# A change to a kernel

A Trainium2 kernel in raw Bass for eight cores. Each change is traced through the code before it is run; then its result is given, and at the end why.

## The kernel

This version passes the check below. Parts that the changes do not touch are left out, as marked.

~~~python
from contextlib import ExitStack
import concourse.bass as bass
from concourse import mybir
F32 = mybir.dt.float32
BF16 = mybir.dt.bfloat16
ALU = mybir.AluOpType
ACT = mybir.ActivationFunctionType
AX_X = mybir.AxisListType.X
D = H = W = 64
C = 32
G = 16
PAIR = 2
# ... lines 13 to 15 left out
OP = OWN // PAIR
PARTS = 2
PART_PAIRS = OP // PARTS
M = 16
KH = 2 * M
KHP = M + 1
KW = M
M3 = 32
# ... lines 24 to 26 left out
ROW = W * C
# ... lines 28 to 35 left out
    def sb(self, name, shape, dt=F32):
        return self.ctx.enter_context(self.nc.sbuf_tensor(f"{self.tag}_{name}", shape, dt, side=self.side))
    def ps(self, name, cols=512):
        return self.ctx.enter_context(self.nc.psum_tensor(f"{self.tag}_{name}", [128, cols], F32))
    def sem(self, name):
        return self.ctx.enter_context(self.nc.semaphore(f"{self.tag}_{name}"))
# ... lines 42 to 73 left out
        ins = dve.bn_stats(st.bn[:, g, :], x[:, g * 128:g * 128 + 128])
# ... lines 75 to 105 left out
        ins = pe.matmul(st.pv[:, d2 * 32:d2 * 32 + 32], st.var[:, d2, :],
                        st.sq[:, :, :].rearrange("p g c -> p (g c)"), start=True, stop=True)
# ... lines 108 to 132 left out
class Layer0:
    QUARTER = NP // 4
# ... lines 135 to 139 left out
        pl = Places(nc, ctx, "L0")
# ... lines 141 to 152 left out
    def read_back(self, eng, spectra_dram, lo, hi, cut=0, cuts=1):
# ... lines 154 to 156 left out
        rows = PAIR * (hi - lo)
        at, many = 0, 2 * rows
        eng.dma_start(self.modes[4 * at + quarter:4 * (at + many - 1) + quarter + 1:4, cut * width:(cut + 1) * width],
                      spectra_dram[quarter].rearrange("r d h k f -> (r d) (h k f)")
                      [at:at + many, cut * width:(cut + 1) * width]).then_inc(self.modes_in, 16)
        self.read += 1
    def read_few(self, eng, spectra_dram, lo, hi, ri, first, last, sem):
# ... lines 164 to 166 left out
        at = ri * D // 4 + PAIR * (lo % self.QUARTER)
        start = 4 * at + quarter
        dst = self.modes[start:start + 4 * (many - 1) + 1:4, :].rearrange("p (a f) -> p a f", a=4)
        src = spectra_dram[quarter].rearrange("r d h k f -> (r d) (h k f)")[at:at + many].rearrange("p (a f) -> p a f", a=4)
        eng.dma_start(dst[:, :, first * 256:last * 256], src[:, :, first * 256:last * 256]).then_inc(sem, 16)
    def place(self, half):
        if half < self.FIRST:
            return half, None, 1
        turn, slot = divmod(half - self.FIRST, self.RING)
# ... lines 176 to 187 left out
def phase_forward(nc, x, consts, spectra_dram, l0):
    with ExitStack() as ctx:
        pl = Places(nc, ctx, "A")
        BUFS = 5
        last, (once, turned) = l0.w_buf[l0.EARLY], l0.once
        X = [once[:, 0:ROW], once[:, ROW:2 * ROW], last[:, 0:ROW], last[:, ROW:2 * ROW], pl.sb("x4", [128, ROW])[:]]
        XN = [turned[:, p * ROW:(p + 1) * ROW] for p in range(2)]
        rows = [pl.sb(f"rows{p}", [128, G, 2, PAIR * KHP]) for p in range(2)]
# ... lines 196 to 206 left out
        s_h, s_rows, s_w, s_z = pl.sem("h"), pl.sem("rows"), pl.sem("w"), pl.sem("z")
# ... lines 208 to 212 left out
        PIECE_AT = {2 + 7 * i // 4: divmod(i, l0.PIECES) for i in range(l0.EARLY * l0.PIECES)}
        READ_AT = {hi + 4 + cut: (hi - l0.QUARTER, hi, cut) for hi in (8, 16, 24) for cut in range(4)}
        def store(eng, n, signs):
            p, (quarter, at) = n % ZBUFS, divmod(n, l0.QUARTER)
            eng.wait_ge(s_z, 2 * (n + 1))
            for sign in signs:
                for ri in range(2):
                    lo = sign * 64 + ri * 32
                    dst = spectra_dram[quarter, ri, at * PAIR:(at + 1) * PAIR, :, :, sign * 128:sign * 128 + 128]
# ... lines 222 to 271 left out
        def _(act):
            def keep_rows(n, b):
# ... lines 274 to 277 left out
                act.activation(rows[n % 2][:, lo:hi].rearrange("p g r n -> p (g r n)"),
                               P_h[b][:, 0:(hi - lo) * 2 * PAIR * KHP], ACT.Copy).then_inc(s_rows, 1)
# ... lines 280 to 375 left out
        def _(pe):
# ... lines 377 to 401 left out
            def over_w(n):
# ... lines 403 to 405 left out
                for half in range(2):
                    for ri in range(2):
                        ins = pe.matmul(P_z[n % 2][half][:, 0:8 * PAIR * KHP], fw[:, ri, :],
                                        rows[n % 2][:, half * 8:half * 8 + 8, ri], start=(ri == 0), stop=(ri == 1))
# ... lines 410 to 422 left out
def phase_depth(nc, l0, keep, spectra_dram, images_dram):
    with ExitStack() as ctx:
        pl = Places(nc, ctx, "B")
        TILES, HALVES = 2 * KW, 4 * KW
        READS = l0.read
        T = pl.sb("t", [128, KH, C])
        SZ = [pl.sb(f"sz{p}", [128, 4, 8, 4, 2, 8]) for p in range(2)]
        cross = pl.sb("cross", [128, 128, 8])
        R = [pl.sb(f"r{p}", [128, 4, 2, C]) for p in range(2)]
        Y = [(pl, Places(nc, ctx, "B", side="right"))[p].sb(f"y{p}", [128, 2, 4, 4, C]) for p in range(2)]
# ... lines 433 to 444 left out
        def store_images(eng, g, groups):
            eng.wait_ge(s_y, 8 * g + 8)
            for kg in groups:
                eng.dma_start(dst[g, kg], Y[g % 2][kg * 32:kg * 32 + 2 * OWN].rearrange("p h k w o -> p h k (w o)")
                              ).then_inc(y_out[g % 2], 16)
        def operands(eng, copy, share, kw):
# ... lines 451 to 455 left out
            for k4 in (share, 2 + share):
                for rq in range(4):
                    role, q = divmod(rq, 2)
# ... lines 459 to 462 left out
        def _(sp):
# ... lines 464 to 468 left out
            for u in range(l0.FIRST, HALVES):
                before = l0.place(u)[1]
                sp.wait_ge(s_mm, before + 1)
# ... lines 472 to 474 left out
                if before > l0.RING:
# ... lines 476 to 493 left out
        def _(act):
            def copy(dst, src):
                return act.activation(dst, src, ACT.Copy)
            def keep_rows(t):
                kw, hh = divmod(t, 2)
# ... lines 499 to 543 left out
        def _(pe):
# ... lines 545 to 554 left out
            def products(t, half):
                u = 2 * t + half
                kw, hh = divmod(t, 2)
# ... lines 558 to 564 left out
                for k2 in range(2):
                    for s in range(2):
                        at = k2 * 512 + s * 256
                        for kg in range(4):
                            ins = pe.matmul(P_m[half][kg * 32:kg * 32 + 32, at:at + 256],
                                            SZ[kw % 2][:, 2 * half + k2, hh * 4 + kg, 2 * s:2 * s + 2]
                                            .rearrange("p r q b -> p (r q b)"), w[:, k2, kg, s],
                                            start=True, stop=True, tile_position=(0, kg * 32))
# ... lines 573 to 590 left out
class LayerConstants:
    KG = KNOTS // 4
    def __init__(self, nc, ctx, while_made, consts, params):
        pl, tmp = Places(nc, ctx, "K", side="right"), Places(nc, while_made, "M", side="right")
        KG = self.KG
# ... lines 596 to 601 left out
        self.SG = pl.sb("sg", [128, 16, (H + 2) * PAIR], BF16)
        self.WC = pl.sb("wc", [128, 3, 6, C], BF16)
# ... lines 604 to 607 left out
        self.CA, self.CB = pl.sb("ca", [128, KG, C]), pl.sb("cb", [128, KG, C])
# ... lines 609 to 611 left out
        self.BT, self.pick = tmp.sb("bt", [128, C]), tmp.sb("pick", [128, C])
        self.both = tmp.sb("both", [128, G])
        self.bias4 = tmp.sb("bias4", [128, 4 * C])
        self.wsp = tmp.sb("wsp", [128, BASES])
        self.w4, self.wsum = tmp.sb("w4", [128, 4 * 9, C]), tmp.sb("wsum", [128, 9 * C])
# ... lines 617 to 622 left out
    def loads(self):
        grid, spline_w, conv_w, conv_b = self.params
        jobs = [(self.gk[:], grid.rearrange("(o k) -> o k", o=1).broadcast_to([128, KNOTS]), self.s_param),
                (self.bias4[:], conv_b.rearrange("m c -> (m c)").rearrange("(o k) -> o k", o=1).broadcast_to([128, 4 * C]),
                 self.s_param)]
        jobs.append((self.w4[0:C], conv_w.rearrange("m a b c o -> c (m a b) o"), self.s_taps))
        for g in range(4):
            jobs.append((self.wsp[g * C:g * C + C], spline_w, self.s_param))
        for dst, name in ((self.gh, "gh0"), (self.gw, "gw0"), (self.fh, "fh3"), (self.fw, "fw3"), (self.ident, "ident"),
                          (self.gavg, "gavg"), (self.gsum, "gsum"), (self.avg, "avg"), (self.var, "var"), (self.dc, "dc3")):
            jobs.append((dst[:], self.consts[name], self.s_const))
        return jobs
    def spread_taps(self, eng):
        eng.wait_ge(self.s_taps, 16)
        for g in range(1, 4):
            eng.dma_start(self.w4[g * C:g * C + C], self.w4[0:C]).then_inc(self.s_param, 16)
# ... lines 639 to 641 left out
    def make(self, dve, tile):
# ... lines 643 to 647 left out
        elif tile == 13:
            self.conv_bias(dve)
        elif tile == 17:
            self.knot_products(dve)
        elif tile == 20:
            self.spline_pieces(dve)
        elif tile == 23:
            self.spline_middle(dve)
        elif tile == 26:
# ... lines 657 to 661 left out
    def conv_taps(self, dve):
# ... lines 663 to 667 left out
        for g in range(4):
            rows = slice(g * C, g * C + C)
            for dw in range(3):
                ins = dve.tensor_copy(self.WC[rows, :, g + 2 - dw, :], taps[rows, :, dw, :])
# ... lines 672 to 674 left out
    def own_channel(self, dve, to):
        for g in range(4):
            rows = slice(g * C, g * C + C)
            self.link(dve, dve.tensor_tensor(self.pick[rows], self.BT[rows], self.ident[rows, rows], ALU.mult))
# ... lines 679 to 714 left out
    def spline_weights(self, dve):
        mid = self.gk[:, MID:MID + 1]
        for k in range(4):
            rows, knots = slice(k * C, k * C + C), slice(k * self.KG, (k + 1) * self.KG)
            self.link(dve, dve.tensor_scalar(self.rel[rows], self.gk[rows, knots], mid[rows], None, ALU.subtract))
            self.link(dve, dve.tensor_scalar(self.far[rows], self.rel[rows], -1.0 if k < 2 else 1.0, None, ALU.mult))
            for g in range(self.KG):
                knot = k * self.KG + g
                self.link(dve, dve.tensor_scalar(self.CB[rows, g], self.ident[rows, rows], self.coef[rows, knot:knot + 1],
                                                 1.0 if k < 2 else -1.0, ALU.mult, ALU.mult))
                self.link(dve, dve.tensor_scalar(self.CA[rows, g], self.ident[rows, rows], self.coef[rows, knot:knot + 1],
                                                 self.far[rows, g:g + 1], ALU.mult, ALU.mult))
        self.link(dve, dve.tensor_scalar(self.low[:], self.rel[:], 0.0, None, ALU.min))
        self.link(dve, dve.tensor_scalar(self.high[:], self.rel[:], 0.0, None, ALU.max))
        self.link(dve, dve.tensor_scalar(self.shut[:], self.rel[:], -1.0, None, ALU.mult))
def phase_images(nc, x, keep, conv3_w, images_dram, spectra3_dram, mixed_dram, out):
    with ExitStack() as ctx:
        pl = Places(nc, ctx, "C")
        KG = keep.KG
        gh, gw, fh, fw, ident, gavg, gsum = keep.gh, keep.gw, keep.fh, keep.fw, keep.ident, keep.gavg, keep.gsum
        SG, WC, CA, CB, apart = keep.SG, keep.WC, keep.CA, keep.CB, keep.apart
        low, high, shut, dc = keep.low, keep.high, keep.shut, keep.dc
# ... lines 737 to 744 stand in the diff
        QK = [pl.sb(f"square{b}", [128, ROW])[:] for b in range(4)]
        X3 = [pl.sb(f"x3{i}", [128, ROW]) for i in range(OP)]
        hw = pl.sb("rows", [128, 4 * 512])
        Z = [pl.sb(f"z{p}", [128, G, PAIR * M3]) for p in range(2)]
        PA = [pl.ps(f"pa{k}") for k in range(3)]
        PB = [pl.ps(f"pb{k}") for k in range(2)]
        PF, PU = pl.ps("pf"), pl.ps("pu")
        P_s = pl.ps("pstat")
        st = RowStats(pl, P_s, keep.avg, keep.var)
        bn1 = pl.sb("bn1", [128, PAIR, 12])
        ms1 = pl.sb("ms1", [128, PAIR])
        vr1 = pl.sb("vr1", [128, PAIR])
# ... lines 757 to 772 left out
        ring = pl.sem("ring")
        free = [pl.sem(f"free{k}") for k in range(2)]
# ... lines 775 to 779 left out
        s_dev1, s_middle, s_lines = pl.sem("dev1s"), pl.sem("middles"), pl.sem("lines")
        first_in, first_pool = [[pl.sem(f"{name}{b}") for b in range(4)] for name in ("first_in", "first_pool")]
        sp_in, pool_in = [pl.sem(f"sp_in{h}") for h in range(2)], [pl.sem(f"pool_in{h}") for h in range(2)]
        s_w, s_q = pl.sem("ws"), pl.sem("qs")
        s_sum, s_sumu, s_ub = pl.sem("sums"), pl.sem("sums_u"), pl.sem("ubs")
        s_x2, s_pm2, s_mean2, s_sg, s_bar = pl.sem("x2s"), pl.sem("pm2s"), pl.sem("mean2s"), pl.sem("sgs"), pl.sem("bars")
        s_t = pl.sem("turned_back")
        s_cv = pl.sem("cv")
        s_x3 = pl.sem("x3s")
        xv = x.rearrange("(n d) h w c -> n h d (w c)", d=PAIR)
        outv = out.rearrange("(n d) h w c -> n h d (w c)", d=PAIR)
        TURNS, GROUPS = M3 // 4, M3 // 8
# ... lines 792 to 798 stand in the diff
        H3, BK = [[PB[0], PB[1]], [PU, P_s]], [*PA, PF]
        gw3 = pl.sb("gw3", [128, 128])
        s_h3, s_ai3, s_ai3_dve = pl.sem("h3"), pl.sem("ai3"), pl.sem("ai3_dve")
        w3_in = [pl.sem(f"w3_in{e}") for e in range(2)]
        xd_in = [pl.sem(f"xd_in{u}") for u in range(GROUPS)]
# ... lines 804 to 813 stand in the diff
        def last(i):
            return i == OP - 1
        def end(i):
            return i >= OP - 2
        assert OP == 4
        TAKEN = [("back0", 0, 2), ("turn", 0, 4), ("back0", 1, 2), ("turn", 1, 4)]
        for i in range(OP):
            if not end(i):
                TAKEN.append(("back0", i + 2, 2))
            if not first(i):
                TAKEN.append(("rows3", i - 1, 4))
# ... lines 825 to 842 stand in the diff
        def block_use(kind, i, b):
            return 4 * BLOCKS.index((kind, i)) + b
        def block_bank(kind, i, b):
            return PA[block_use(kind, i, b) % 3]
        def block_free(eng, kind, i, b):
            before = block_use(kind, i, b) - 3
            if before >= 0:
                (was, n), c = BLOCKS[before // 4], before % 4
                eng.wait_ge(s_x1 if was == "x1" else s_x3, 4 * n + c + 1)
        def squared(eng, i, n):
            eng.wait_ge(s_q, TILES * i + n + 1)
        def clamped(eng, i, half):
            eng.wait_ge(s_w, TILES * i + TILES // 2 * (half + 1))
        def copied(eng, i, b):
# ... lines 857 to 859 left out
            elif b % 2 == 0:
                eng.wait_ge(sp_in[b // 2], 16 * ON_SP * i)
                eng.wait_ge(pool_in[b // 2], 16 * (16 - ON_SP) * i)
        def copies(eng, i, lo, hi, at, cols, sem):
            for k, w4 in [divmod(n, 4) for n in range(lo, hi)]:
                eng.dma_start(TT[k * C:k * C + C, w4, at:at + cols], XT[i % 3][w4 * C:w4 * C + C, at:at + cols]
                              ).then_inc(sem, 16)
        def load_images(eng, i, images):
            for d2 in images:
                eng.dma_start(IM[i % 2][d2 * 64:d2 * 64 + 64], images_dram[i * PAIR + d2].rearrange("r k f -> (r k) f")
                              ).then_inc(im_in[i % 2], 16)
        def store_z(eng, i, p, channels):
            for l in range(2):
                k, before, use = bank_of("spectra3", i, l)
                eng.wait_ge(free[k], before + 1)
            for c2 in channels:
                for ri in range(2):
                    lo = c2 * 64 + ri * 32
                    at = i % PART_PAIRS * PAIR * M3
                    eng.dma_start(spectra3_dram[i // PART_PAIRS, :, :, c2, ri, at:at + PAIR * M3],
                                  Z[p][lo:lo + 32]).then_inc(z_out[p], 16)
        def load_spectra3(eng, e, u, turns, bands):
            for p in range(2):
                eng.wait_ge(z_out[p], 64 * (e + 1))
# ... lines 884 to 898 stand in the diff
            at = i % PART_PAIRS * PAIR
            for d2 in images:
                for ri in range(2):
                    eng.dma_start(IM3[i][d2 * 64 + ri * 32:d2 * 64 + ri * 32 + 32].rearrange("p (k n) -> p k n", k=4),
                                  mixed_dram[i // PART_PAIRS, :, :, ri, at + d2]).then_inc(im3_in[i], 16)
        def rows3_part(i, b2, d2):
            return AI3[i % 2][:, 8 * b2:8 * b2 + 8].rearrange("q g (h d) -> q (g h) d", d=PAIR)[:, :, d2]
        def rows3_kept(eng, i, b2):
            done = 4 * i + 2 * b2 + 2
            if i > PART_PAIRS:
                done -= 2
            elif i == PART_PAIRS:
# ... lines 911 to 913 left out
        def store_out(eng, i):
            eng.wait_ge(s_y3, 4 * i + 4)
            eng.dma_start(outv[i], Y3[i]).then_inc(y3_out, 16)
        @block.sync
        def _(sp):
            def load(i):
                if later(i):
                    sp.wait_ge(ring, bank_of("turn", i - 2, 3)[2])
# ... lines 922 to 928 left out
            def load_weights3(e):
                clamped(sp, OP - 1, e)
                sp.dma_start(TT[:, :, e * 1024:e * 1024 + 1024],
                             conv3_w[e * TURNS // 2:(e + 1) * TURNS // 2].rearrange("t p f -> p t f")).then_inc(w3_in[e], 16)
# ... lines 933 to 950 left out
            sp.dma_start(gw3[:], keep.consts["gw3"]).then_inc(table3_in, 16)
            load_weights3(0)
            sp.wait_ge(s_clear, 3)
            load_spectra3(sp, 0, 0, 6, range(4))
            load_weights3(1)
            sp.wait_ge(s_clear, 4)
            load_spectra3(sp, 0, 3, 2, range(4))
            store_z(sp, 2, 0, (0, 1))
            store_mixed(sp, 0, range(4))
            sp.wait_ge(s_sum, TILES * OP)
            load_mixed(sp, 0, (0, 1))
# ... lines 962 to 968 stand in the diff
            load_mixed(sp, 3, (0, 1))
            for i in range(1, OP):
                store_out(sp, i)
            sp.wait_ge(y3_out, 16 * OP)
        @block.gpsimd
        def _(pool):
            pool.memset(st.mhalf[:, :, :], -0.5).then_inc(st.s_mh, 1)
            pool.wait_ge(st.s_mh, 1)
            def channel_root(i):
                pool.wait_ge(s_ve1, i + 1)
                if not first(i):
# ... lines 980 to 986 left out
            def clear(u):
                if u < 2:
                    pool.wait_ge(ring, bank_of("turn", OP - 2 + u, 3)[2])
                elif u == 2:
                    pool.wait_ge(s_t, 4 * (OP - 1))
                    pool.wait_ge(s_sg, 2 * OP - 2)
# ... lines 993 to 999 left out
            for i in range(OP):
                if not last(i):
# ... lines 1002 to 1010 left out
        def _(act):
            def rows_back(i):
                for l in range(2):
                    k, before, use = bank_of("back0", i, l)
                    act.wait_ge(ring, use)
                    if l == 0 and not first(i):
                        act.wait_ge(s_y, 4 * i)
                    act.activation(AI[:, :, :, l], PB[k][:, :].rearrange("q (g h) -> q g h", g=8),
                                   ACT.Copy).then_inc(free[k], 1)
            def turned(i, blocks):
                for b in blocks:
                    k, before, use = bank_of("turn", i, b)
                    act.wait_ge(ring, use)
                    if b == 0 and i >= 3:
                        act.wait_ge(s_t, 4 * (i - 2))
                        act.wait_ge(s_sg, 2 * i - 4)
                    act.activation(XT[i % 3][:, b * 512:b * 512 + 512], PB[k][:, :], ACT.Copy).then_inc(free[k], 1)
            def rows3(i, parts):
                for l in parts:
                    k, before, use = bank_of("rows3", i, l)
                    act.wait_ge(ring, use)
                    if l == 0 and not first(i):
                        act.wait_ge(ring, bank_of("spectra3", i - 1, 1)[2])
                    act.activation(hw[:, l * 512:l * 512 + 512], PB[k][:, :], ACT.Copy).then_inc(free[k], 1)
            def after_conv(i, blocks):
                for b in blocks:
                    act.wait_ge(s_cv, 4 * i + b + 1)
                    act.activation(X3[i][:].rearrange("q (c w) -> q w c", w=W)[:, 16 * b:16 * b + 16],
                                   block_bank("x3", i, b)[:, :].rearrange("q (w c) -> q w c", c=C), ACT.Copy).then_inc(s_x3, 1)
            def square(i, n):
                if n >= 4 or not first(i):
# ... lines 1042 to 1060 stand in the diff
                    if b2 == 0 and i >= 2:
                        act.wait_ge(s_py3, 4 * (i - 1))
                    for d2 in range(1 if i == PART_PAIRS else PAIR):
                        act.activation(rows3_part(i, b2, d2), H3[b2][d2][:, :], ACT.Copy).then_inc(s_ai3, 1)
            load_images(act, 0, (1,))
            rows_back(0)
            turned(0, (0, 1, 2, 3))
            rows_back(1)
            act.wait_ge(s_tn, 2)
            copies(act, 0, 6, 11, 0, 512, first_in[0])
            turned(1, (0, 1, 2, 3))
            for i in range(OP):
                for n in range(TILES):
                    square(i, n)
                    if n == 3 and not end(i):
                        rows_back(i + 2)
                    if n in (5, 6, 7) and not first(i):
                        after_conv(i - 1, {5: (0,), 6: (1, 2), 7: (3,)}[n])
                    if n in (9, 10) and not first(i):
                        rows3(i - 1, {9: (0, 1), 10: (2, 3)}[n])
                    if n == 11 and not end(i):
# ... lines 1082 to 1098 stand in the diff
            for i in range(PART_PAIRS, OP):
                rows3_back(i)
        @block.vector
        def _(dve):
            def add_x1(i, blocks):
                if blocks[0] == 0:
                    dve.wait_ge(x_in[i % 2], 16 * (i // 2 + 1))
                xg = X[i % 2].rearrange("q (w o g) -> q g w o", o=4, g=8)
                for b in blocks:
                    dve.wait_ge(s_y, 4 * i + b + 1)
                    part = xg[:, 2 * b:2 * b + 2]
                    dve.tensor_tensor(part, block_bank("x1", i, b)[:, :].rearrange("q (g w o) -> q g w o", g=2, o=4), part,
                                      ALU.add).then_inc(s_x1, 1)
            def normalise(i):
                xi = XT[i % 3].rearrange("q (w h d) -> q d w h", h=H, d=PAIR)
                for half in range(2):
                    for b in (2 * half, 2 * half + 1):
                        k, before, use = bank_of("turn", i, b)
                        dve.wait_ge(free[k], before + 1)
# ... lines 1118 to 1123 left out
            def deviations(i):
# ... lines 1125 to 1131 left out
                dve.scalar_tensor_tensor(dd1[:], dv1[:], float(H * W // 16), dv1[:], ALU.mult,
# ... lines 1133 to 1140 left out
            def scale_in(i):
# ... lines 1142 to 1147 left out
                xi = XT[i % 3].rearrange("q (w h d) -> q d w h", h=H, d=PAIR)
# ... lines 1149 to 1153 left out
            def spectra(i):
# ... lines 1155 to 1161 left out
                for l in range(2):
                    k, before, use = bank_of("spectra3", i, l)
                    dve.wait_ge(ring, use)
                    dve.tensor_tensor(Z[p][:, l * 8:l * 8 + 8].rearrange("q g (d h) -> q g d h", d=PAIR),
                                      PB[k][:, :].rearrange("q (g d h) -> q g d h", g=8, d=PAIR),
                                      st.rstd[p][:, :, l * 8:l * 8 + 8].rearrange("q d g -> q g d").unsqueeze(3)
                                      .broadcast_to([128, 8, PAIR, M3]), ALU.mult).then_inc(free[k], 1)
# ... lines 1169 to 1176 left out
            def add_spline(i, b):
# ... lines 1178 to 1180 left out
                xi = XT[i % 3][:, b * 512:b * 512 + 512].rearrange("q (w h d) -> q d w h", h=H, d=PAIR)
                ui, fi = [t[:, :].rearrange("q (w h d) -> q d w h", h=H, d=PAIR) for t in (PU, PF)]
                ub = UB[:].rearrange("q d (w h) -> q d w h", h=H)
# ... lines 1184 to 1192 left out
            def signs(i):
# ... lines 1194 to 1200 left out
                for d2 in range(PAIR):
                    dve.tensor_scalar(SG[:, :, PAIR:PAIR + PAIR * H].rearrange("q w (h d) -> q d w h", d=PAIR)[:, d2],
                                      XT[i % 3].rearrange("q (w h d) -> q d w h", h=H, d=PAIR)[:, d2],
                                      bar[:, d2:d2 + 1], 0.5, ALU.is_ge, ALU.subtract).then_inc(s_sg, 1)
# ... lines 1205 to 1215 left out
            for i in range(OP):
                if not first(i):
                    add_spline(i - 1, 3)
                if not last(i):
# ... lines 1220 to 1222 left out
                if not last(i):
# ... lines 1224 to 1227 left out
                if not last(i):
# ... lines 1229 to 1231 left out
                if not last(i):
# ... lines 1233 to 1247 left out
                    add_x1(i + 2, (3,))
                add_spline(i, 2)
                if not first(i):
                    row_stats_end(dve, st, i - 1, (i - 1) % 2)
                if not last(i):
                    for n in range(3):
                        clamp(i + 1, n)
                if not first(i):
                    spectra(i - 1)
            add_spline(OP - 1, 3)
            signs(OP - 1)
            back_stats(OP - 1)
# ... lines 1260 to 1266 stand in the diff
                    dve.wait_ge(s_y3, 4 * (i - 1))
                if i == PART_PAIRS:
                    dve.wait_ge(s_py3, 4 * (i - 1))
                    for b2 in range(2):
                        dve.wait_ge(s_h3, 4 * i + 2 * b2 + 2)
                        dve.tensor_copy(rows3_part(i, b2, 1), H3[b2][1][:, :]).then_inc(s_ai3_dve, 1)
                for b in range(4):
                    dve.wait_ge(s_py3, 4 * i + b + 1)
                    dve.tensor_tensor(yg[:, 4 * b:4 * b + 4],
                                      BK[b][:, :].rearrange("q (g w o) -> q g w o", g=4, o=2),
                                      xg[:, 4 * b:4 * b + 4], ALU.add).then_inc(s_y3, 1)
        @block.tensor
        def _(pe):
            def back0(i):
                pe.wait_ge(im_in[i % 2], 32 * (i // 2 + 1))
                for l in range(2):
                    k, before, use = bank_of("back0", i, l)
                    if before:
                        pe.wait_ge(free[k], before)
                for g in range(8):
                    for ri in range(2):
                        for d2 in range(PAIR):
                            rows = slice(d2 * 64, d2 * 64 + 64)
                            ins = pe.matmul(PB[d2][ri * 64:ri * 64 + 64, g * 64:g * 64 + 64], IM[i % 2][rows, g::8],
                                            gh[rows, ri * 64:ri * 64 + 64], start=True, stop=True,
                                            tile_position=(d2 * 64, ri * 64))
                            if g == 7 and ri == 1:
                                ins.then_inc(ring, 1)
            def back0_w(i, blocks):
                if blocks[0] == 0:
                    for l in range(2):
                        k, before, use = bank_of("back0", i, l)
                        pe.wait_ge(free[k], before + 1)
                for b in blocks:
                    block_free(pe, "x1", i, b)
                    for half in range(2):
                        ins = pe.matmul(block_bank("x1", i, b)[:, half * 256:half * 256 + 256],
                                        AI[:, 2 * b + half].rearrange("q h d -> q (h d)"), gw[:, :], start=True, stop=True)
                    ins.then_inc(s_y, 1)
            def turn(i, blocks):
                if blocks[0] == 0:
                    pe.wait_ge(s_x1, 4 * i + 4)
                for b in blocks:
                    k, before, use = bank_of("turn", i, b)
                    if before:
                        pe.wait_ge(free[k], before)
                    for n in range(4):
                        at = (4 * b + n) * 128
                        ins = pe.transpose(PB[k][:, n * 128:n * 128 + 128], X[i % 2][:, at:at + 128], ident[:, :])
                    ins.then_inc(ring, 1)
# ... lines 1317 to 1324 left out
            def conv(i, b):
                if b == 0:
                    pe.wait_ge(s_sg, 2 * i + 2)
                lo, bank = b * 512, block_bank("x3", i, b)
                blocks = range(max(4 * b - 1, 0), min(4 * b + 5, 16))
                for blk in blocks:
                    c0 = max((4 * blk - 1) * C, lo)
                    c1 = min((4 * blk + 5) * C, lo + 512)
                    off = (4 * blk - 1) * C
                    for dh in range(3):
                        ins = pe.matmul(bank[:, c0 - lo:c1 - lo], SG[:, blk, PAIR * dh:PAIR * dh + 128],
# ... lines 1336 to 1338 left out
            def forward3(i, parts):
                if parts[0] == 0:
                    pe.wait_ge(s_x3, 4 * i + 4)
                for l in parts:
                    k, before, use = bank_of("rows3", i, l)
                    pe.wait_ge(free[k], before)
                    for n in range(8):
                        at = (8 * l + n) * W
                        for ri in range(2):
                            ins = pe.matmul(PB[k][ri * 64:ri * 64 + 64, n * 64:n * 64 + 64], X3[i][:, at:at + W],
                                            fh[:, ri * 64:ri * 64 + 64], start=True, stop=True, tile_position=(0, ri * 64))
                    ins.then_inc(ring, 1)
            def forward3_w(i, l):
                k, before, use = bank_of("spectra3", i, l)
                pe.wait_ge(free[k], before)
                for m in range(2):
                    row_bank, emptied, _ = bank_of("rows3", i, 2 * l + m)
                    pe.wait_ge(free[row_bank], emptied + 1)
                pe.wait_ge(st.s_own, i + 1)
                hv = hw[:].rearrange("q (g c n) -> q c g n", g=G, c=2)
                for c2 in range(2):
                    pe.matmul(PB[k][c2 * 64:c2 * 64 + 64, :], fw[:, :], hv[:, c2, l * 8:l * 8 + 8],
                              start=True, stop=False, skip_group_check=True, tile_position=(0, c2 * 64))
                pe.matmul(PB[k][:, 0:512:M3], dc[:, :], st.own[:, l * 8:l * 8 + 8].rearrange("q g d -> q (g d)"),
                          start=False, stop=True, skip_group_check=True).then_inc(ring, 1)
            def turn_back(i, b):
                pe.wait_ge(s_x2, 8 * i + 2 * b + 2)
                block_free(pe, "x3", i, b)
                for n in range(4):
                    at = (4 * b + n) * 128
                    ins = pe.matmul(block_bank("x3", i, b)[:, n * 128:n * 128 + 128], XT[i % 3][:, at:at + 128], ident[:, :],
                                    start=(n == 0), stop=False, is_transpose=True, skip_group_check=True)
                ins.then_inc(s_t, 1)
            def add_up(i, n):
# ... lines 1373 to 1376 left out
                for w4 in range(4):
                    ins = pe.matmul(PU[w4 * C:w4 * C + C, :], CB[:, g], QK[n % 4][:, w4 * 512:w4 * 512 + 512],
                                    start=(g == 0), stop=(g == KG - 1), tile_position=(0, w4 * C))
                if g == KG - 1:
                    ins.then_inc(s_sumu, 1)
                if g == 0 and (n > 0 or not first(i)):
                    pe.wait_ge(s_x2, 8 * i + 2 * b)
                for w4 in range(4):
                    ins = pe.matmul(PF[w4 * C:w4 * C + C, :], CA[:, g], QK[n % 4][:, w4 * 512:w4 * 512 + 512],
                                    start=(g == 0), stop=(g == KG - 1), tile_position=(0, w4 * C))
                ins.then_inc(s_sum, 1)
# ... lines 1388 to 1409 stand in the diff
                    pe.wait_ge(im3_in[i], 64)
                if i >= 1:
                    rows3_kept(pe, i - 1, b2)
                elif b2 == 0:
                    for l in range(2):
                        k, before, use = bank_of("spectra3", OP - 1, l)
                        pe.wait_ge(free[k], before + 1)
                else:
                    pe.wait_ge(s_ub, 8 * OP)
                    pe.wait_ge(st.s_vr, OP)
                for g in range(8):
                    for ri in range(2):
                        for d2 in range(PAIR):
                            rows, part = slice(d2 * 64, d2 * 64 + 64), slice(ri * 64, ri * 64 + 64)
                            ins = pe.matmul(H3[b2][d2][part, g * 64:g * 64 + 64], IM3[i][rows, 8 * b2 + g::16],
                                            gh[rows, part], start=True, stop=True, tile_position=(d2 * 64, ri * 64))
                            if g == 7 and ri == 1:
                                ins.then_inc(s_h3, 1)
            def over_w3(i, b):
                rows3_kept(pe, i, b // 2)
                if i == 0:
# ... lines 1431 to 1437 stand in the diff
                    ins = pe.matmul(BK[b][:, g * 128:g * 128 + 128], AI3[i % 2][:, 4 * b + g], gw3[:, :],
                                    start=True, stop=True)
                ins.then_inc(s_py3, 1)
            back0(0)
            back0_w(0, (0, 1, 2, 3))
            turn(0, (0, 1, 2, 3))
            back0(1)
            mean1_tensor(0)
            variance1_tensor(0)
            back0_w(1, (0, 1, 2, 3))
            turn(1, (0, 1, 2, 3))
            back0(2)
            for i in range(OP):
                for n in range(TILES):
# ... lines 1452 to 1456 left out
                    if n == 1 and not last(i):
# ... lines 1458 to 1461 left out
                    if n == 2 and not last(i):
# ... lines 1463 to 1465 left out
                    if n == 3 and not first(i):
                        conv(i - 1, 1)
                        conv(i - 1, 2)
                    if n == 4 and not first(i):
                        turn_back(i - 1, 3)
                        conv(i - 1, 3)
                    if n in (5, 6, 7) and not end(i):
                        back0_w(i + 2, {5: (0, 1), 6: (2,), 7: (3,)}[n])
                    if n in (6, 7) and not first(i):
                        forward3(i - 1, {6: (0, 1), 7: (2, 3)}[n])
                    if n == 8 and not first(i):
# ... lines 1477 to 1484 stand in the diff
                        for l in range(2):
                            forward3_w(i - 1, l)
                    if n == 11:
                        turn_back(i, 0)
# ... lines 1489 to 1496 stand in the diff
            conv(OP - 1, 3)
            forward3(OP - 1, (0, 1, 2, 3))
            row_mean_tensor(pe, st, OP - 1)
            forward3_w(OP - 1, 0)
            row_variance_tensor(pe, st, OP - 1)
            forward3_w(OP - 1, 1)
            pe.wait_ge(table3_in, 48)
            for i in range(MIX_AFTER):
                for b2 in range(2):
# ... lines 1506 to 1513 stand in the diff
                for b in range(4):
                    over_w3(i, b)
            over_h3(PART_PAIRS, 0)
            over_h3(PART_PAIRS, 1)
            for b2 in range(2):
                for b in (2 * b2, 2 * b2 + 1):
                    over_w3(PART_PAIRS, b)
                over_h3(OP - 1, b2)
            for b in range(4):
                over_w3(OP - 1, b)
def tables():
# ... lines 1525 to 1549 left out
    quarter, at, part = np.meshgrid(np.arange(4), np.arange(D // 4), np.arange(2), indexing="ij")
    out["fd0"] = np.zeros((128, 128))
    out["fd0"][4 * (D // 4 * part + at) + quarter] = depth[part * D + quarter * (D // 4) + at]
# ... lines 1553 to 1558 left out
    k3 = np.arange(M3)
    c3, s3 = cis(k3, n, H)
# ... lines 1561 to 1563 left out
    weight = np.where(k3 == 0, 1.0, 2.0)[:, None] / (H * W)
    order = k3.reshape(M3 // 4, 4).T.reshape(-1)
# ... lines 1566 to 1568 left out
    out["var"] = np.stack([np.repeat((np.arange(128) % 2 == d)[:, None], 128, 1) / (H * W * 2.0)
# ... lines 1570 to 1573 left out
    out["gsum"] = same / (H * W * 2.0)
    out["ident"] = np.eye(128)
    out["dc3"] = np.zeros((128, 128))
    out["dc3"][:, 0::64] = -H * W / 128 * (H * W * 2.0)
    out["diag8"] = (np.arange(128)[:, None] % 8 == np.arange(8)[None, :]).astype(float)
    return {k: np.ascontiguousarray(v, dtype=np.float32) for k, v in out.items()}
def build(nc, args, consts, out):
# ... lines 1581 to 1583 left out
    images = scratch("images", [OWN, 2, KH, KW * C])
    spectra3 = scratch("spectra3", [PARTS, M3, G, 2, 2, PART_PAIRS * PAIR * M3])
    mixed = scratch("mixed", [PARTS, M3, 4, 2, PART_PAIRS * PAIR, M3 // 4 * C])
    params = (args["L1_conv_grid"], args["L1_conv_W"], args["L2_conv_W"], args["L2_conv_b"])
    with ExitStack() as kept:
# ... lines 1589 to 1594 left out
        phase_images(nc, args["x_own"], keep, args["L3_conv_W"], images, spectra3, mixed, out)
_WHOLE = ["x", "L1_conv_grid", "L1_conv_W", "L2_conv_W", "L2_conv_b"]
def weight_tiles(inputs):
    import numpy as np
    tiles = np.empty((KW, 2, 2, 2, 2, 2, 2, G // 2, 2, 4, 2, C, M // 2), np.float32)
    for n in range(4):
        dh, hh = divmod(n, 2)
        for role, part in enumerate("ri"):
# ... lines 1603 to 1605 left out
            w = w.reshape(2, G // 2, 2, C, 2, M // 2, 4, 2, 2, KW)
            tiles[:, hh, :, :, role, :, :, :, :, :, dh] = w.transpose(9, 7, 4, 0, 2, 1, 8, 6, 3, 5)
    return tiles.reshape(4 * KW, 128, 4096)
def kernel(**inputs):
# ... lines 1610 to 1620 left out
    args["L3_conv_W"] = shared("L3_conv_W", "in_L3_conv_W", np.ascontiguousarray(
        np.asarray(inputs["L3_conv_W"]).reshape(M3, M3 // 4, 4, C, C).transpose(1, 2, 3, 0, 4).reshape(M3 // 4, 128, M3 * C)))
    args["x_own"] = nc.dram_tensor("in_x_own", (OWN, H, W, C), F32, kind="ExternalInput").ap()
# ... lines 1624 to 1628 left out
    out = nc.dram_tensor("out_y", (OWN, H, W, C), F32, kind="ExternalOutput").ap()
    build(nc, args, consts, out)
    in_maps = []
    for core in range(CORES):
        own = slice(core * OWN, core * OWN + OWN)
        in_maps.append({**arrays, "in_x_own": np.ascontiguousarray(arrays["in_x"][own]),
# ... lines 1635 to 1637 left out
~~~

## The check

Each version is built for the chip and then run in the instruction-level simulator with its race detector on. The run must end, and the outputs must be finite and agree with the reference within bounds. A version can fail by a data race, a semaphore race, a deadlock, NaN or inf, wrong values, a read of memory that it has not written, or a refusal by the build. The simulator fills memory that was never written with NaN and refuses most reads of bytes that still belong to an earlier tile. The race detector takes semaphore waits and drains, with what follows from them, as order. Queue order serves between TensorE's matmuls and transposes, except in the row-tile case below; on another engine it does not order a compute instruction's write after an earlier compute instruction's read, whatever the distance. It also counts as data races, when nothing orders them, two engines on one PSUM bank and 32-partition quadrant, reads included; two matmuls from different row tiles of one tiling mode into one bank and quadrant; and two Pool instructions in which different Q7 cores both read or both write the same 16 partitions, the cores being counted from each operand's start partition. A wait on an engine's compute instruction covers its earlier compute instructions. Most reads of SBUF or PSUM bytes last written under another tensor's name are refused, padding included.

## Change 1, to the kernel above

~~~diff
--- before.py
+++ after.py
@@ -737,8 +737,9 @@
         mid, f0, slope0 = keep.gk[:, MID:MID + 1], keep.f0, keep.slope0
         four = pl.sb("four", [128, 4, ROW])
         X = [four[:, p] for p in range(2)]
-        IM = [pl.sb(f"im{p}", [128, 512]) for p in range(2)]
-        AI = pl.sb("ai", [128, 8, H, PAIR])
+        early = pl.sb("early", [128, ROW])
+        IM = [early[:, p * 512:p * 512 + 512] for p in range(2)]
+        AI = early[:, 1024:ROW].rearrange("q (g h d) -> q g h d", g=8, d=PAIR)
         XT = [pl.sb(f"xt{p}", [128, ROW])[:] for p in range(2)] + [four[:, 2]]
         TT = pl.sb("copies", [128, 4, ROW])
         WK = [four[:, 3]] + [pl.sb(f"wk{b}", [128, ROW])[:] for b in (1, 2)]
@@ -792,7 +793,8 @@
         MIX_AFTER = 1
         XD = four[:].rearrange("p u f -> p (u f)").rearrange("p (t k n h) -> p t k n h", t=TURNS, k=4, h=M3)
         WD = [TT[:, t % 4, t // 4 * 1024:t // 4 * 1024 + 1024].rearrange("p (h o) -> p h o", h=M3) for t in range(TURNS)]
-        GS = [XT[1 - e].rearrange("p (s t o) -> p s t o", t=TURNS, o=C) for e in range(PARTS)]
+        GS = [[tile.rearrange("p (s t o) -> p s t o", t=TURNS, o=C) for tile in tiles]
+              for tiles in ((XT[1], early[:]), (XT[0], hw[:]))]
         IM3 = [QK[i // 2][:, i % 2 * M3 * C:(i % 2 + 1) * M3 * C] for i in range(OP)]
         Y3 = [QK[2], QK[3], X3[0][:], X3[1][:]]
         AI3 = [WK[1 + p].rearrange("p (g n) -> p g n", g=16) for p in range(2)]
@@ -804,10 +806,10 @@
         mixed_out = [pl.sem(f"mixed_out{e}") for e in range(PARTS)]
         im3_in = [pl.sem(f"im3_in{i}") for i in range(OP)]
         y3_out, s_clear, table3_in = pl.sem("y3_out"), pl.sem("clear"), pl.sem("table3_in")
-        s_mix, s_mixed = pl.sem("mix"), pl.sem("mixed")
+        s_mix, s_mixed, s_mixed_dve = pl.sem("mix"), pl.sem("mixed"), pl.sem("mixed_dve")
         s_py3, s_y3 = pl.sem("py3"), pl.sem("y3")
         src3 = spectra3_dram.rearrange("e (t k) g c r f -> e k (g c) t (r f)", k=4)
-        dst3 = mixed_dram.rearrange("e (s j) k r d n -> e j (k r d) s n", j=4)
+        dst3 = mixed_dram.rearrange("e (x s j) k r d n -> e x j (k r d) s n", x=2, j=2)
         block = ctx.enter_context(nc.Block())
         def first(i):
             return i == 0
@@ -825,18 +827,22 @@
             if not end(i):
                 TAKEN.append(("turn", i + 2, 4))
             if last(i):
-                TAKEN.append(("mix3", 0, 2))
+                TAKEN.append(("mix3", 0, 4))
             if not first(i):
                 TAKEN.append(("spectra3", i - 1, 2))
-        TAKEN += [("mix3", 2, 2), ("rows3", OP - 1, 4), ("spectra3", OP - 1, 2)]
+        TAKEN += [("mix3", 4, 4), ("rows3", OP - 1, 4), ("spectra3", OP - 1, 2)]
         TURN_OF = {(what, i): sum(t[2] for t in TAKEN[:at]) for at, (what, i, _) in enumerate(TAKEN)}
         def bank_of(what, i, l):
             n = TURN_OF[what, i] + l
             return n % 2, n // 2, n + 1
-        def mix3_use(u):
-            return bank_of("mix3", u // 2 * 2, u % 2)
-        def mix3_bank(e, u):
-            return BK[u] if e else PB[mix3_use(u)[0]]
+        def mix3_use(t):
+            return bank_of("mix3", t // 4 * 4, t % 4)
+        def mix3_bank(e, t):
+            return BK[t % 4] if e else PB[mix3_use(t)[0]]
+        def mix3_kept(eng, t):
+            eng.wait_ge(s_mixed, t // 2 + 1)
+            if t:
+                eng.wait_ge(s_mixed_dve, (t + 1) // 2)
         TILES = 4 * KG
         ON_SP = 10
         BLOCKS = [("x1", 0), ("x1", 1), ("x1", 2), ("x3", 0), ("x1", 3), ("x3", 1), ("x3", 2), ("x3", 3)]
@@ -884,15 +890,17 @@
             for k in bands:
                 eng.dma_start(XD[k * C:k * C + C, 2 * u:2 * u + turns, k].rearrange("q t n h -> q t (n h)"),
                               src3[e, k][:, 2 * u:2 * u + turns]).then_inc(xd_in[u], 16)
+        def mixed_half(e, t, x):
+            return mix3_bank(e, t)[:, :].rearrange("q (s x o) -> q x s o", x=2, o=C)[:, x]
         def store_mixed(eng, e, rows):
             if e == 0:
-                for u in (2, 3):
-                    k, before, use = mix3_use(u)
+                for t in (TURNS - 2, TURNS - 1):
+                    k, before, use = mix3_use(t)
                     eng.wait_ge(free[k], before + 1)
             else:
-                eng.wait_ge(s_mixed, GROUPS)
-            for j in rows:
-                eng.dma_start(dst3[e, j], GS[e][j * 32:j * 32 + 32].rearrange("q s t o -> q s (t o)")
+                mix3_kept(eng, TURNS - 1)
+            for x, j in [divmod(row, 2) for row in rows]:
+                eng.dma_start(dst3[e, x, j], GS[e][x][j * 64 + x:j * 64 + 64:2].rearrange("q s t o -> q s (t o)")
                               ).then_inc(mixed_out[e], 16)
         def load_mixed(eng, i, images):
             eng.wait_ge(mixed_out[i // PART_PAIRS], 16 * 4)
@@ -962,7 +970,7 @@
             store_z(sp, 3, 1, (0,))
             load_mixed(sp, 1, (0, 1))
             for u in (0, 2):
-                sp.wait_ge(ring, mix3_use(u + 1)[2])
+                sp.wait_ge(ring, mix3_use(2 * u + 3)[2])
                 load_spectra3(sp, 1, u, 4, (0, 1))
             store_mixed(sp, 1, (0, 1))
             load_mixed(sp, 2, (0,))
@@ -1042,19 +1050,19 @@
                     act.wait_ge(s_sum, TILES * i + n - 3)
                 act.wait_ge(s_w, TILES * i + n + 1)
                 act.activation(QK[n % 4], WK[n % 3], ACT.Square, bias=shut[:, n % KG:n % KG + 1]).then_inc(s_q, 1)
-            def keep_mixed(e, groups):
-                for u in groups:
-                    k, before, use = mix3_use(u)
+            def keep_mixed(e, turns):
+                for t in turns:
+                    k, before, use = mix3_use(t)
                     if e == 0:
                         act.wait_ge(ring, use)
                     else:
-                        act.wait_ge(s_mix, u + 1)
-                    if (e, u) == (1, 0):
+                        act.wait_ge(s_mix, t + 1)
+                    if (e, t) == (1, 0):
                         act.wait_ge(s_t, 4 * OP)
                         act.wait_ge(s_sg, 2 * OP)
-                    act.activation(GS[e][:, :, 2 * u:2 * u + 2].rearrange("q s t o -> q t s o"),
-                                   mix3_bank(e, u)[:, :].rearrange("q (t s o) -> q t s o", t=2, o=C),
-                                   ACT.Copy).then_inc(s_mixed if e else free[k], 1)
+                    for x in range(2):
+                        ins = act.activation(GS[e][x][:, :, t], mixed_half(e, t, x), ACT.Copy)
+                    ins.then_inc(s_mixed if e else free[k], 1)
             def rows3_back(i):
                 for b2 in range(2):
                     act.wait_ge(s_h3, 4 * i + 2 * b2 + 2)
@@ -1082,17 +1090,17 @@
                         turned(i + 2, (0, 1, 2, 3))
                     if n == 11 and last(i):
                         keep_mixed(0, (0, 1))
-            keep_mixed(0, (2, 3))
+            keep_mixed(0, range(2, TURNS))
             after_conv(OP - 1, (0, 1, 2, 3))
             rows3(OP - 1, (0, 1, 2, 3))
             store_z(act, OP - 1, 1, (1,))
             rows3_back(0)
             for u in (0, 2):
-                act.wait_ge(ring, mix3_use(u + 1)[2])
+                act.wait_ge(ring, mix3_use(2 * u + 3)[2])
                 load_spectra3(act, 1, u, 4, (2, 3))
-            keep_mixed(1, (0, 1))
+            keep_mixed(1, (0, 2))
             store_out(act, 0)
-            keep_mixed(1, (2, 3))
+            keep_mixed(1, (4, 6))
             store_mixed(act, 1, (2, 3))
             rows3_back(1)
             load_mixed(act, 2, (1,))
@@ -1260,7 +1268,18 @@
             row_stats_middle(dve, st, OP - 1)
             row_stats_end(dve, st, OP - 1, 1)
             spectra(OP - 1)
+            def keep_mixed(t):
+                dve.wait_ge(s_mix, t + 1)
+                if t == 1:
+                    dve.wait_ge(s_t, 4 * OP)
+                    dve.wait_ge(s_sg, 2 * OP)
+                for x in range(2):
+                    ins = dve.tensor_copy(GS[1][x][:, :, t], mixed_half(1, t, x))
+                ins.then_inc(s_mixed_dve, 1)
             for i in range(OP):
+                if i == MIX_AFTER:
+                    for t in range(1, TURNS, 2):
+                        keep_mixed(t)
                 xg = X3[i][:].rearrange("q (o g w) -> q g w o", o=2, g=16)
                 yg = Y3[i].rearrange("q (w o g) -> q g w o", o=2, g=16)
                 if i >= 2:
@@ -1388,22 +1407,23 @@
             def mean2_tensor(i):
                 pe.wait_ge(s_x2, 8 * i + 8)
                 pe.matmul(pm2, gsum[:, :], sum2[:].rearrange("q b d -> q (b d)"), start=True, stop=True).then_inc(s_pm2, 1)
-            def mix3(e, u):
-                if u % (GROUPS // 2) == 0:
-                    pe.wait_ge(w3_in[u // (GROUPS // 2)], 16)
-                if (e, u) in ((0, 0), (0, 3), (1, 0), (1, 2)):
-                    pe.wait_ge(xd_in[u], 128 if (e, u) == (1, 0) else 64)
-                bank = mix3_bank(e, u)
-                if e == 1:
-                    pe.wait_ge(s_y3, 4 * (MIX_AFTER - 1) + u + 1)
+            def mix3(e, t):
+                if t % (TURNS // 2) == 0:
+                    pe.wait_ge(w3_in[t // (TURNS // 2)], 16)
+                if (e, t) in ((0, 0), (0, 6), (1, 0), (1, 4)):
+                    pe.wait_ge(xd_in[t // 2], 128 if (e, t) == (1, 0) else 64)
+                bank = mix3_bank(e, t)
+                if e == 0:
+                    pe.wait_ge(free[mix3_use(t)[0]], mix3_use(t)[1])
+                elif t < 4:
+                    pe.wait_ge(s_y3, 4 * (MIX_AFTER - 1) + t + 1)
                 else:
-                    pe.wait_ge(free[mix3_use(u)[0]], mix3_use(u)[1])
-                for t in range(2):
-                    for h in range(M3):
-                        at, row = (t * TURNS + h // 4) * C, h % 4 * 32
-                        ins = pe.matmul(bank[row:row + 32, at:at + C],
-                                        XD[:, 2 * u + t].rearrange("q k n h -> q (k n) h")[:, :, h], WD[2 * u + t][:, h],
-                                        start=True, stop=True, tile_position=(0, row))
+                    mix3_kept(pe, t - 4)
+                rows = XD[:, t].rearrange("q k n h -> q (k n h)")
+                for h in range(M3 // 2):
+                    at, half = h // 2 * 2 * C, h % 2 * 64
+                    ins = pe.matmul(bank[half:half + 64, at:at + 2 * C], rows[:, h::M3 // 2], WD[t][:, h::M3 // 2],
+                                    start=True, stop=True, tile_position=(0, half))
                 ins.then_inc(s_mix if e else ring, 1)
             def over_h3(i, b2):
                 if b2 == 0:
@@ -1431,7 +1451,7 @@
                     pe.wait_ge(s_x3, 4 * OP)
                     pe.wait_ge(s_x2, 8 * OP)
                 elif i == MIX_AFTER:
-                    pe.wait_ge(s_mixed, b + 1)
+                    mix3_kept(pe, 4 + b)
                 else:
                     pe.wait_ge(s_y3, 4 * (i - 1) + b + 1)
                 for g in range(4):
@@ -1477,8 +1497,9 @@
                         row_mean_tensor(pe, st, i - 1)
                     if n in (8, 9) and not end(i):
                         turn(i + 2, {8: (0, 1), 9: (2, 3)}[n])
-                    if n in (8, 9) and last(i):
+                    if n in (8, 10) and last(i):
                         mix3(0, n - 8)
+                        mix3(0, n - 7)
                     if n == 9 and not first(i):
                         row_variance_tensor(pe, st, i - 1)
                     if n == 10 and not first(i):
@@ -1489,8 +1510,8 @@
             turn_back(OP - 1, 1)
             turn_back(OP - 1, 2)
             mean2_tensor(OP - 1)
-            mix3(0, 2)
-            mix3(0, 3)
+            for t in range(4, TURNS):
+                mix3(0, t)
             for b in range(3):
                 conv(OP - 1, b)
             turn_back(OP - 1, 3)
@@ -1506,8 +1527,8 @@
                     over_h3(i, b2)
                 for b in range(4):
                     over_w3(i, b)
-            for u in range(GROUPS):
-                mix3(1, u)
+            for t in range(TURNS):
+                mix3(1, t)
             for i in range(MIX_AFTER, PART_PAIRS):
                 for b2 in range(2):
                     over_h3(i, b2)
~~~

### Trace

1. Hunks, in order.
 - `early` [128, ROW] replaces `im0`, `im1`, `ai`; `IM` and `AI` become views.
 - `GS` becomes pairs: part 0 is (`XT[1]`, `early`), part 1 is (`XT[0]`, `hw`).
 - New semaphore `s_mixed_dve`; `dst3` splits the row as (x s j).
 - `TAKEN` gives mix3 4+4 turns; `mix3_use`, `mix3_bank` and `mix3_kept` go by turn t.
 - `mixed_half` splits columns and `store_mixed` uses partition step 2.
 - The sp and act ring waits use `mix3_use(2 * u + 3)`.
 - ACT `keep_mixed` goes per turn; after the mix of part 1, ACT takes t = 0, 2, 4, 6 and DVE t = 1, 3, 5, 7.
 - `mix3` issues 16 matmuls of 64 rows by 64 columns per turn; `over_w3(1, b)` waits `mix3_kept(pe, 4 + b)`.
 - PE calls at n = 8 and 10, then t = 4..7, then t = 0..7 for part 1.

2. Space and views. Old: 2·2048 + 4096 = 8192 bytes per partition; `early` is 2048·4 = 8192. `AI` takes columns 1024..2047 = 8·64·2. `IM[p]` takes 0..511 and 512..1023. All are indexed as before, on an AP in place of a tensor. No growth.

3. Arithmetic of `mix3`. `XD[:, t]` is k 4, n 8, h 32, flat 1024. `rows[:, h::16]` has 64 columns, m = 2·(k n) + x, holding row h + 16x. `WD[t][:, h::16]` is [128, 2, 32], so 64 moving columns (x', o). Output partition is half + 2·(k n) + x, column h//2·64 + 32x' + o. Only x = x' is wanted. For h = 15: at = 448, ending at 512; half = 64, ending at 128. Both fit one bank.

4. Is the wanted half the one stored? `mixed_half` splits columns (s x o), s = h//2. `GS[e][x][j * 64 + x:j * 64 + 64:2]` takes partitions of parity x: x=1, j=1 gives 65, 67, ..., 127, which is 32 rows in (k n) order. The row is 16x + 2s + j, exactly `(x s j)` in `dst3`, with j = h % 2. Shapes are [32, 8, 256] on both sides. The cross products x ≠ x' are copied but never stored. Step 2 lies in dim 0 of a DMA, as `self.modes[...:4]` already does with 4.

5. Flags and tiles. Every matmul starts and stops its own block, so clearing bits over a bank × quadrant changes no data, as the Trainium skill's PSUM page states. K = 128 in both tiles (0, 0) and (0, 64): one row tile, two column tiles, so no row-tile conflict. `forward3` uses the same positions.

6. Ring order. In the last image PE issues rows3(2) at n = 6, 7, mix3 t = 0, 1 at n = 8 and t = 2, 3 at n = 10, then `forward3_w(2, ...)`, whose block stands later in the n = 10 pass. `TAKEN` lists rows3, mix3 0 (4), spectra3 2. They agree. After the loop t = 4..7 come before rows3(3) and spectra3(3), as in the list. Four extra turns keep the bank parity.

7. Deadlock question: PE at n = 10 needs t = 0, 1 kept (ACT at n = 11), and `forward3_w(2, l)` then needs t = 2, 3 kept, which ACT does only after its loop. `square(3, 11)` waits `s_sum` at 36 + 8 if TILES = 12, given by `add_up(3, 7)`, already issued. If TILES were 16, `square(3, 15)` would need `add_up(3, 11)`, behind the blocked PE, and this would hang. KNOTS is not printed. The schedule, whose last special index is 11, points to KG = 3, TILES = 12; then ACT's loop ends at n = 11 and `keep_mixed(0, range(2, TURNS))` frees t = 2, 3 at once. The old code also had PE's `forward3_w(2)` wait for ACT's n = 11 copies, so the clamp of tile 11 was already needed before it.

8. After that: PE t = 4, 5 need spectra3(2) freed by DVE `spectra(2)`, which follows `forward3_w(2)`. `mean2_tensor(3)` needs `add_spline(3, 3)`, whose sums need `square(3, 11)`, done. `turn_back(3, 2)` asks `block_free` for `s_x3` ≥ 12, from after_conv(2, ...) at n = 5..7. `turn_back(3, 3)`, which needs after_conv(3, 0), comes after mix3. No cycle is seen.

9. Loads. Part 0: `load_spectra3(sp, 0, 0, 6, ...)` brings t = 0..5 on `xd_in[0]` (64), and `xd_in[3]` covers 6, 7; waits sit at t = 0 and 6. Part 1: 128 at t = 0, and `xd_in[2]` 64 at t = 4. `w3_in` is waited at t = 0 and 4, matching `WD`'s `t // 4`. Overwriting XD t = 0..3 waits for turn 3's ring, t = 4..7 for turn 7's. Exact.

10. Reuse of `early` by ACT at image 3. Last readers are PE back0(3) and back0_w(3). ACT's `turned(3, ...)` waits for ring turns issued after both, so the reads are covered. The IM DMA is complete because back0(3) waited for 64 on `im_in[1]`. `early` is one name throughout, so the name rule holds.

11. Reuse of `hw` for part 1. `forward3_w(3, 1)` reads it last; mix3(1, t) follows on PE and both keepers wait on `s_mix`. Wait t + 1 covers earlier PE work. ACT's previous writes reached PE through `free`, so DVE's writes are ordered too. hw is not used for part 0, when rows3 was still to come.

12. `XT[0]`: `turn_back(3)` and `signs(3)` read it. ACT waits `s_t` 16 and `s_sg` 8 at t = 0, DVE at t = 1, including its own sign reads. ACT and DVE write different t columns, disjoint bytes.

13. Banks in part 1. t < 4 waits `s_y3` ≥ t + 1, image 0's read of `BK[t]`. t = 4: s_mixed ≥ 1. t = 5: s_mixed ≥ 1, dve ≥ 1. t = 7: 2 and 2, so DVE has finished t = 3. `over_w3(1, 0)`: 3 and 2, ACT finished t = 4; `over_w3(1, 3)`: 4 and 4. ACT stays on `BK[0]`, `BK[2]` and DVE on `BK[1]`, `BK[3]`, so no two readers meet there.

14. Progress and stores. DVE keeps its turns after image 0 and before image 1; PE needs nothing of image 1 before mix3(1). ACT's `store_out(act, 0)` needs s_y3 = 4, which precedes. `store_mixed(1)` waits 4 and 4, the full counts. Four DMAs, rows 0, 1 on sp and 2, 3 on act, give 64 on `mixed_out[1]`. Part 0 waits for `free` of t = 6 and 7, whose single increments sit on the second copy.

15. Weighing. No fault is found in printed lines. The tightest point is the longer PE wait at n = 10, closed by ACT's copies directly following its loop if TILES is 12. The riskiest new access is DVE's write of `hw`, closed by `dve.wait_ge(s_mix, t + 1)`. The hidden lines (KNOTS, clamp order, semaphore total) leave some doubt. The forecast is a pass.

Verdict before the run: it passes the check (chance of passing: 85 in 100).

### Result

The version passed the check. It also gave the right result on a Trainium2 chip.

## Why change 1 passed

A near version failed with a data race:

~~~text
PsumBankConflict: PSUM bank conflict (core 0): Activation READ(C_pa0) and the earlier DVE READ(C_pa0) both use PSUM bank 0, partitions 0-31, and nothing orders them: the earlier instruction is DVE instruction #1575 and engine Activation is only synchronized with DVE instructions through #1571.
Prior Instruction I-7637 : DVE TensorCopy wait:S[C_mix]>=1 out=[dt.float32@C_rows_set:[[2048, 128], [256, 8], [1, 32]]] in=[dt.float32@C_pa0_set+32:[[512, 128], [64, 8], [1, 32]]]  update:S[C_mixed_dve]++1
[cut]
~~~

From that version to this one:

~~~diff
--- before.py
+++ after.py
@@ -841,6 +841,7 @@
             return BK[t % 4] if e else PB[mix3_use(t)[0]]
         def mix3_kept(eng, t):
-            eng.wait_ge(s_mixed, t + 1)
-            eng.wait_ge(s_mixed_dve, t + 1)
+            eng.wait_ge(s_mixed, t // 2 + 1)
+            if t:
+                eng.wait_ge(s_mixed_dve, (t + 1) // 2)
         TILES = 4 * KG
         ON_SP = 10
@@ -1060,5 +1061,5 @@
                         act.wait_ge(s_t, 4 * OP)
                         act.wait_ge(s_sg, 2 * OP)
-                    for x in range(1 if e else 2):
+                    for x in range(2):
                         ins = act.activation(GS[e][x][:, :, t], mixed_half(e, t, x), ACT.Copy)
                     ins.then_inc(s_mixed if e else free[k], 1)
@@ -1098,7 +1099,7 @@
                 act.wait_ge(ring, mix3_use(2 * u + 3)[2])
                 load_spectra3(act, 1, u, 4, (2, 3))
-            keep_mixed(1, range(4))
+            keep_mixed(1, (0, 2))
             store_out(act, 0)
-            keep_mixed(1, range(4, TURNS))
+            keep_mixed(1, (4, 6))
             store_mixed(act, 1, (2, 3))
             rows3_back(1)
@@ -1270,8 +1271,13 @@
             def keep_mixed(t):
                 dve.wait_ge(s_mix, t + 1)
-                dve.tensor_copy(GS[1][1][:, :, t], mixed_half(1, t, 1)).then_inc(s_mixed_dve, 1)
+                if t == 1:
+                    dve.wait_ge(s_t, 4 * OP)
+                    dve.wait_ge(s_sg, 2 * OP)
+                for x in range(2):
+                    ins = dve.tensor_copy(GS[1][x][:, :, t], mixed_half(1, t, x))
+                ins.then_inc(s_mixed_dve, 1)
             for i in range(OP):
                 if i == MIX_AFTER:
-                    for t in range(TURNS):
+                    for t in range(1, TURNS, 2):
                         keep_mixed(t)
                 xg = X3[i][:].rearrange("q (o g w) -> q g w o", o=2, g=16)
~~~

The easiest place to break was splitting one copy job over two engines that both read PSUM. After `mix3(1, t)` fills `BK[t % 4]`, ACT runs `keep_mixed(1, (0, 2))` and `(4, 6)`, while DVE runs `for t in range(1, TURNS, 2)`. In these copies ACT meets only `BK[0]` and `BK[2]`, DVE only `BK[1]` and `BK[3]`.

The near version split each turn by `x`: ACT copied half 0 and DVE half 1 of the same bank, both released by the same `s_mix` count. Its message shows I-7637 waiting for `S[C_mix]>=1` and reading `C_pa0_set+32`, which is t = 0, x = 1, with an Activation read of `C_pa0` not ordered after it. The Activation instruction is not printed; it is likely the x = 0 copy of the same turn. Disjoint columns do not help. The rule, given by the message and by the Trainium skill's PSUM page, is that two engines may not access one bank and quadrant together, reads included.

Reuse is closed by `mix3_kept`. PE refills `BK[0]` at t = 4 after `s_mixed` 1, and `BK[3]` at t = 7 after counts 2 and 2. `over_w3(1, b)` waits for 3/2, 3/3, 4/3 and 4/4 (`s_mixed`/`s_mixed_dve`), so DVE's adds, which follow `s_py3`, come after ACT's reads of `BK[0]` and `BK[2]`.

The trace in hindsight. Step 13 decided it: it recounts the `mix3_kept` waits correctly and gives ACT and DVE different banks, the separation that the near version lacked. Steps 3 and 4 recount as well: h = 15 ends at column 512 and partition 128, and x = 1, j = 1 takes partitions 65 to 127. Steps 10 to 12 order the reuse of `early`, `hw` and `XT[0]`.

Step 7 rested on a guess, "points to KG = 3, TILES = 12", and on unprinted lines for where `add_up` and the clamps stand; step 8 leaned on that too. The pass settles that no deadlock occurs in this schedule, though it does not print KNOTS.

To carry over. When PSUM evacuation is divided between ScalarE and VectorE, check that at each moment they read different banks (or quadrants), since disjoint columns of one bank still conflict, and recount each engine's semaphore before that bank is refilled.
